# A change to a kernel

A Trainium2 kernel in raw Bass. Each change is traced through the code before it is run; then its result is given, and at the end why.

## The inputs

From the reference program:

~~~python
kernel_name = 'mk_xattn_ffn_d1_seqx_r8_4426e5'
~~~

The reference program's inputs, by name, type and shape:

~~~text
x: float32 [64, 128, 128]
ctx_1024: float32 [64, 120, 128]
mask_BxS2_bf0: bool [64, 120]
L0_xattn_Wq: float32 [128, 128]
L0_xattn_bq: float32 [128]
L0_xattn_Wk: float32 [128, 128]
L0_xattn_bk: float32 [128]
L0_xattn_Wv: float32 [128, 128]
L0_xattn_bv: float32 [128]
L0_xattn_Wo: float32 [128, 128]
L0_xattn_bo: float32 [128]
L0_ffn_Wr: float32 [8, 128]
L0_ffn_W1: float32 [8, 128, 512]
L0_ffn_b1: float32 [8, 512]
L0_ffn_W2: float32 [8, 512, 128]
L0_ffn_b2: float32 [8, 128]
~~~

## The kernel

This version passes the check below. Parts that the changes do not touch are left out, as marked.

~~~python
from contextlib import ExitStack
import concourse.bass as bass
from concourse import mybir
F32 = mybir.dt.float32
F32R = mybir.dt.float32r
U32 = mybir.dt.uint32
I32 = mybir.dt.int32
BF16 = mybir.dt.bfloat16
ALU = mybir.AluOpType
ACT = mybir.ActivationFunctionType
AX = mybir.AxisListType
P = 128
MASKED = -float(2**100)
EPS = 1e-5
class At:
    def __init__(self, pair, parity):
        self.pair, self.parity = pair, parity
# ... lines 18 to 20 left out
    def count(self, each, more=0):
        return self.pair * (2 * each) + (self.parity * each + more)
    def uses(self, each, more=0):
        return self.pair * each + (each + more)
def moe_attention(nc, x, ctx, mask, Wq, bq, Wk, bk, Wv, bv, Wo, bo, Wr, W1, b1, W2, b2, out):
    B, S, D = x.shape
    KL = ctx.shape[1]
    E, _, HID = W1.shape
    H, DH = 16, 8
    G, J = 4, 4
    R = 32
    HI2, MHI, MLO, MSK = 16, 24, 25, 26
    NCH = B // 2
    HC = HID // P
    TB = 512
    NTOK = B * S
    TN = TB // P
    NT = (2 * NTOK + E * (TB - 1)) // TB
    REGION = NTOK + TB
    SPARE = E * REGION
    ROW = D + 4
    NOWHERE = 1 << 20
# ... lines 43 to 48 stand in the diff
        two = lambda name: [sem(f"{name}{k}") for k in range(2)]
        xres = sb("xres", [P, B, D])
        x2s = sb("x2s", [P, N2])
# ... lines 52 to 60 stand in the diff
        qb = [sb(f"qb{k}", [P, 2, G, J, S], F32R) for k in range(2)]
        kb = [sb(f"kb{k}", [P, G, J, K2], F32R) for k in range(2)]
        vs_all = [sb(f"vs{k}", [P, 2, H, R]) for k in range(2)]
        vs = [v[0:KL] for v in vs_all]
        NP = 4
        pt_all = [sb(f"pt{k}", [P, J, S]) for k in range(NP)]
        pt = [p[0:KL] for p in pt_all]
# ... lines 68 to 72 left out
        onT = sb("onT", [P, S])
        wq3 = [sb(f"wq{k}", [P, G, J, R], F32R) for k in ("hi", "lo")]
        wk3 = [sb(f"wk{k}", [P, G, J, R], F32R) for k in ("hi", "lo")]
        wst = ots[1][:].rearrange("p g (j r) -> p g j r", j=J)
        wraw = sb("wraw", [P, 4, D])
        brow = sb("brow", [3, 2, D])
# ... lines 79 to 85 stand in the diff
        keep = sb("keep", [3, 1])
        rowsel = [sb(f"rowsel{k}", [P, 1]) for k in "qk"]
        bvb = sb("bvb", [P, 2, D])
        bob = sb("bob", [P, D])
        ident = sb("ident", [P, P])
        wrT = sb("wrT", [P, E])
        wrraw = sb("wrraw", [E, D])
# ... lines 93 to 104 stand in the diff
        tsum = sb("tsum", [P, 2])
        tinv = sb("tinv", [P, 2])
        tidx = sb("tidx", [P, 2, 8], U32)
# ... lines 108 to 112 left out
        before = sb("before", [P, E], BF16)
# ... lines 114 to 121 left out
        posi = [sb(f"posi{k}", [P, 4], I32) for k in range(2)]
# ... lines 123 to 153 left out
        bank = [st.enter_context(nc.psum_tensor(f"bank{k}", [P, 512], F32)) for k in range(8)]
        wide = bank[0:3]
        scores = bank[3:5]
        heads = bank[5]
        small = bank[6:8]
        w_in, w_in2 = sem("w_in"), sem("w_in2")
        x_in, ctx_in = two("x_in"), two("ctx_in")
        mask_in, mask_f, mask_dram = sem("mask_in"), sem("mask_f"), sem("mask_dram")
        mask_row = two("mask_row")
# ... lines 163 to 169 stand in the diff
        v_full, v_taken = sem("v_full"), sem("v_taken")
        mx_done, nm_full, nm_split = sem("mx_done"), sem("nm_full"), sem("nm_split")
        b_full, exp_done, pv_done = sem("b_full"), sem("exp_done"), sem("pv_done")
        ot_taken, ott_full, rc_done, on_done = sem("ot_taken"), sem("ott_full"), sem("rc_done"), sem("on_done")
        ont_full, ont_taken, wo_full, x1_done = sem("ont_full"), sem("ont_taken"), sem("wo_full"), sem("x1_done")
        x2t_full, x2t_taken, rl_full, rl_taken = sem("x2t_full"), sem("x2t_taken"), sem("rl_full"), sem("rl_taken")
        top_max, top_sub, top_exp, top_chain, routed = (sem(k) for k in ("top_max", "top_sub", "top_exp", "top_chain", "routed"))
        pos_full, pos_taken, pos_chain, pos_done, hot_done, kept = (
            sem(k) for k in ("pos_full", "pos_taken", "pos_chain", "pos_done", "hot_done", "kept"))
        scat, rows2, ids_done = two("scat"), sem("rows2"), sem("ids_done")
        zrow_done, spare_done, b_in = sem("zrow_done"), sem("spare_done"), sem("b_in")
        wraw_in, wsplit, wsave = sem("wraw_in"), sem("wsplit"), sem("wsave")
        cnt_full, tables, tail_done = sem("cnt_full"), sem("tables"), sem("tail_done")
        x_tile, w_tile, y_out = two("x_tile"), two("w_tile"), two("y_out")
        xt_full, xt_hi, xt_lo, id_done = sem("xt_full"), sem("xt_hi"), sem("xt_lo"), sem("id_done")
        h_full, h_hi, h_val, h_lo = sem("h_full"), sem("h_hi"), sem("h_val"), sem("h_lo")
        yt_full, yt_taken, yr_full, yr_taken = sem("yt_full"), sem("yt_taken"), sem("yr_full"), sem("yr_taken")
        y_in, fin_a, fin_b = two("y_in"), sem("fin_a"), sem("fin_b")
        xd = nc.dram_tensor("xd", (SPARE + TB, ROW), F32, kind="Internal").ap()
# ... lines 189 to 191 left out
        out_done = sem("out_done")
# ... lines 193 to 209 left out
        def alone(eng, semaphore, value):
            if not isinstance(value, int):
                value = eng.to_reg(value)
                eng.wait_ge(ident_done, 2)
            eng.wait_ge(semaphore, value)
        def exists(s, back):
            return s is None or 0 <= s + back < NCH
        block = st.enter_context(nc.Block())
        @block.sync
        def _(sp):
# ... lines 220 to 230 left out
            def load(c):
                sp.dma_start(xres[:, bass.ds(c.count(2), 2), :],
                             x[bass.ds(c.count(2), 2), :, :].rearrange("b s d -> s b d")).then_inc(x_in[c.parity], 16)
                sp.dma_start(ctxin[c.parity][:, :, :],
                             ctx[bass.ds(c.count(2), 2), :, :].rearrange("b s d -> s b d")).then_inc(ctx_in[c.parity], 16)
# ... lines 236 to 241 left out
            sp.dma_start(xd[SPARE:SPARE + TB, :].rearrange("(p n) w -> p n w", p=P), zrows[:, :, :]).then_inc(spare_done, 16)
            def slot(s, n):
# ... lines 244 to 250 left out
                if exists(n, 2):
                    c = s + 2
                    if n is None or n >= 0:
# ... lines 254 to 260 stand in the diff
                    load(s + 3)
                if exists(n, 1):
                    c = s + 1
                    for ready, dense, blocks, done in ((2, ks, kb, kblk), (4, qs, qb, qblk)):
                        sp.wait_ge(w_free, c.count(12, ready))
                        if n is not None and n < 1:
                            sp.wait_ge(pool_done, 4)
                        for j in range(J):
                            src, dst = (x[c.parity][R * j:R * j + R] for x in (dense, blocks))
                            if blocks is qb:
                                src, dst = src.rearrange("p b g q -> p (b g) q"), dst.rearrange("p b g j q -> p (b g) j q")
                            sp.dma_start(dst[:, :, j, :].bitcast(F32), src.bitcast(F32)).then_inc(done[c.parity], 16)
                    sp.wait_ge(nm_split, c.count(2, 2))
                    sp.wait_ge(qblk[c.parity], c.uses(64))
# ... lines 275 to 284 left out
            for e in range(E):
                row = sp.value_load(tab_t[0:1, e:e + 1], min_val=0, max_val=SPARE - TB)
                sp.dma_start(xd[bass.ds(row, TB), :].rearrange("(p n) w -> p n w", p=P), zrows[:, :, :]).then_inc(tail_done, 16)
            for k in range(2):
                sp.wait_ge(scat[k], 64 * (NCH // 2))
# ... lines 290 to 332 left out
        def _(pool):
            g = nc.gpsimd
            g.memset(ident[:, :], 0.0).then_inc(ident_done, 1)
# ... lines 336 to 347 left out
            g.memset(zrows[:, :, D:D + 1].bitcast(I32), NOWHERE).then_inc(zrow_done, 1)
            for k in range(2):
                g.memset(rows[k][:, :, :, D:ROW], 0.0).then_inc(kept, 1)
            g.iota(eidx[:, :], [[1, E]], base=0, channel_multiplier=0, allow_small_or_imprecise_dtypes=True).then_inc(kept, 1)
            g.iota(region[:, :], [[REGION, E]], base=0, channel_multiplier=0, allow_small_or_imprecise_dtypes=True).then_inc(kept, 1)
            g.iota(idf[:, :], [[S, 2], [NTOK, 2]], base=0, channel_multiplier=1, allow_small_or_imprecise_dtypes=True).then_inc(kept, 1)
# ... lines 354 to 356 left out
            def slot(s, n):
                if n in WSLOTS:
# ... lines 359 to 361 left out
                        pool.wait_ge(wsave, 16 * e)
                    g.tensor_scalar(wsp[:, 0], hid[:], 1.0, 0.0, ALU.mult, ALU.add).then_inc(wsplit, 1)
                    pool.wait_ge(wsplit, 2 * e + 1)
# ... lines 365 to 378 stand in the diff
                    for b in range(2):
# ... lines 380 to 392 stand in the diff
                    rw = rows[r.parity]
                    g.tensor_scalar(rw[:, :, 1, 0:D], rw[:, :, 0, 0:D], 1.0, 0.0, ALU.mult, ALU.add).then_inc(rows2, 1)
                    g.tensor_scalar(rw[:, :, :, D:D + 1].bitcast(I32).rearrange("p b k a -> p (b k a)"), idf[:, :], 1.0, 0.0, ALU.mult, ALU.add).then_inc(rows2, 1)
# ... lines 396 to 401 stand in the diff
                alone(pool, yr_taken, t.count(1, 1))
                for j in range(TN):
                    g.indirect_dma_start(yd, bass.IndirectOffsetOnAxis(ap=idt[k][:, j:j + 1], axis=0), yrow[k][:, j, :], None,
                                         bounds_check=2 * NTOK - 1, oob_is_err=False).then_inc(y_out[k], 16)
            def tile(t, n):
                k = t.parity
                if n != NT:
                    alone(pool, x_tile[k], t.uses(16))
                    if n is None or n >= 2:
                        alone(pool, y_out[k], t.uses(64, -64))
                    g.tensor_copy(idt[k][:, :], xrow[k][:, :, D:D + 1].bitcast(I32).rearrange("p n a -> p (n a)")).then_inc(id_done, 1)
# ... lines 413 to 418 left out
        def _(dve):
            v = nc.vector
            chain = [0]
            def link(ins):
                chain[0] += 1
                ins.then_inc(dve_chain, 1)
                dve.wait_ge(dve_chain, chain[0])
            def put(ins):
                chain[0] += 1
                ins.then_inc(dve_chain, 1)
            put(v.memset(wst[:], 0.0))
            for k in range(4):
                put(v.memset(bst[k][:], 0.0))
            put(v.memset(mv[:], 1.0))
            put(v.memset(stats[:], 1.0))
# ... lines 434 to 439 stand in the diff
            put(v.memset(bst[0][:, :, :, MSK:MSK + 1], 1.0))
            put(v.memset(bst[1][:, :, :, MHI:MLO + 1], 1.0))
            dve.wait_ge(mask_in, 16)
            v.tensor_copy(maskf[:, :], masku[:, :]).then_inc(mask_f, 1)
            dve.wait_ge(ident_done, 2)
            idv = ident[:, :].rearrange("p (j r) -> p j r", j=J)
            for k, r0 in ((0, 16), (1, 8)):
                put(v.tensor_reduce(rowsel[k][:, :], idv[:, :, r0:r0 + 8], op=ALU.add, axis=AX.XY))
# ... lines 448 to 453 left out
            for k in range(2):
# ... lines 455 to 457 left out
                src = bst[3] if k == 1 else bst[0]
# ... lines 459 to 469 left out
            v.tensor_copy(wrT[:, :], small[0][:, 0:E]).then_inc(prep, 1)
# ... lines 471 to 475 left out
            def normalise(m, first):
                s, k = m
                src = small[0][:, :].rearrange("p (h r) -> p h r", h=H)
                dve.wait_ge(ott_full, s.count(2, k + 1))
                if not first:
                    dve.wait_ge(on_done, s.count(2, k))
                v.reciprocal(rden[:].rearrange("p g j -> p (g j)"), src[:, :, DH]).then_inc(rc_done, 1)
                dve.wait_ge(rc_done, s.count(2, k + 1))
                if not first:
                    dve.wait_ge(ont_full, s.count(2, k))
                v.tensor_tensor(on[:], src[:, :, 0:DH],
                                rden[:].rearrange("p g (j a) -> p (g j) a", a=1).to_broadcast([P, H, DH]),
                                ALU.mult).then_inc(on_done, 1)
            def residual(m):
                s, k = m
                dve.wait_ge(wo_full, s.count(2, k + 1))
                dve.wait_ge(xbo_done, s.count(1, 0 if k < 0 else 1))
                xb = xres[:, bass.ds(s.count(2, k), 1), :].rearrange("p a d -> p (a d)")
                v.tensor_tensor(xb, small[1][:, 0:D], xb, ALU.add).then_inc(x1_done, 1)
# ... lines 495 to 502 stand in the diff
                def unsplit(u):
# ... lines 504 to 530 stand in the diff
                    dve.wait_ge(x_in[f.parity], f.uses(16))
                    todo += [(b, xres[:, bass.ds(f.count(2, b), 1), :]) for b in range(2)]
                if exists(n, -1):
                    dve.wait_ge(x1_done, s.count(2))
                    todo += [(2 + b, xres[:, bass.ds(s.count(2, b - 2), 1), :]) for b in range(2)]
                if todo:
                    if n != -2:
                        dve.wait_ge(ln_done, (s + 2).count(1))
                    for b, src in todo:
                        last = v.bn_stats(stats[:, b, :], src.rearrange("p a d -> p (a d)"))
                    last.then_inc(ln_chain, 1)
                    alone(dve, ln_chain, (s + 2).count(LN, 1))
                    for b, src in todo:
                        last = v.bn_aggr(mv[:, b, :], stats[:, b, :])
                    last.then_inc(ln_chain, 1)
                    dve.wait_ge(ln_chain, (s + 2).count(LN, 2))
                    v.tensor_scalar(ve[:, :], mv[:, :, 1], EPS, None, ALU.add).then_inc(ln_chain, 1)
                def best(u):
                    b, gg = divmod(u, G)
# ... lines 550 to 570 stand in the diff
                        r = s + -1
                        dve.wait_ge(scat[r.parity], r.uses(64, -64))
                        dve.wait_ge(rl_full, s.count(1, -1))
                    for b, src in todo:
                        dst = xn[s.parity][:, b, :] if b < 2 else rows[1 - s.parity][:, b - 2, 0, 0:D]
                        last = v.tensor_scalar(dst, src.rearrange("p a d -> p (a d)"), mv[:, b, 0:1], rstd[:, b:b + 1],
                                               ALU.subtract, ALU.mult)
                    last.then_inc(ln_done, 1)
                if exists(n, -2):
# ... lines 580 to 582 left out
                    v.tensor_tensor(place[:], small[1][:, 16:16 + 2 * E].rearrange("p (b e) -> p b e", b=2),
                                    region[:].rearrange("p (a e) -> p a e", a=1).to_broadcast([P, 2, E]), ALU.add).then_inc(pos_taken, 1)
                    v.tensor_tensor(before[:, :], before[:, :], taken2[:, :], ALU.add).then_inc(pos_chain, 1)
                    dve.wait_ge(pos_taken, r.count(1, 1))
                    for b in range(2):
                        last = v.tensor_tensor(placed[:, 2 * b:2 * b + 2, :], hot[:, b, :, :],
                                               place[:, b:b + 1, :].to_broadcast([P, 2, E]), ALU.mult)
                    last.then_inc(pos_chain, 1)
                    dve.wait_ge(pos_chain, r.count(C, 2))
                    v.tensor_reduce(posf[:, :], placed[:], op=ALU.add, axis=AX.X).then_inc(pos_chain, 1)
                    dve.wait_ge(pos_chain, r.count(C, 3))
                    if exists(n, -4):
# ... lines 595 to 600 stand in the diff
                    normalise((s, 0), n == 0)
                if exists(n, 1):
                    for u in range(4, 8):
                        best(u)
                if exists(n, 0):
                    residual((s, 0))
                if exists(n, -1):
                    alone(dve, rl_full, s.count(1))
# ... lines 609 to 617 left out
                    last.then_inc(rl_taken, 1)
                    v.tensor_tensor(topd[:], top[:], top[:, :, 0:1].to_broadcast([P, 2, E]), ALU.subtract).then_inc(top_sub, 1)
                if exists(n, 1):
                    dve.wait_ge(nm_full, c.count(1, 1))
                    nsrc = small[0][0:J * G * 2, 0:S]
                    v.tensor_scalar(negm[k][:, 0, :], nsrc, -1.0, None, ALU.mult).then_inc(nm_split, 1)
                    dve.wait_ge(nm_split, c.count(2, 1))
                    v.scalar_tensor_tensor(negm[k][:, 1, :], nsrc, -1.0, negm[k][:, 0, :], ALU.mult, ALU.subtract).then_inc(nm_split, 1)
                if exists(n, -1):
                    dve.wait_ge(rl_taken, s.count(1))
                    v.tensor_copy(pick[:, :].rearrange("p (b k) -> p b k", b=2), tidx[:, :, 0:2]).then_inc(top_chain, 1)
                    dve.wait_ge(top_exp, s.count(1))
                    v.tensor_reduce(tsum[:, :], tope[:], op=ALU.add, axis=AX.X).then_inc(top_chain, 1)
# ... lines 631 to 652 left out
            for k, step in enumerate((1, 2, 4)):
                old, new = cum[k], cum[k + 1]
# ... lines 655 to 666 left out
            def lower(t, c):
                dve.wait_ge(h_val, t.count(HC, c + 1))
                v.tensor_tensor(hhl[:, 1, c, :], hid[:, c % 2, :], hhl[:, 0, c, :], ALU.subtract).then_inc(h_lo, 1)
            def lower_x(t):
                dve.wait_ge(xt_hi, t.count(1, 1))
                v.tensor_tensor(xTl[:, :], bank[4][:, :], xTh[:, :], ALU.subtract).then_inc(xt_lo, 1)
            def rows_out(t, first):
                dve.wait_ge(yr_full, t.count(1, 1))
                if not first:
                    dve.wait_ge(y_out[t.parity], t.uses(64, -64))
# ... lines 677 to 688 left out
            def combine(q):
                dve.wait_ge(y_in[q.parity], q.uses(32))
                for i, done in enumerate((fin_a, fin_b)):
                    if i:
                        dve.wait_ge(fin_a, q.count(1, 1))
                    for b in range(TN):
                        xb = xres[:, bass.ds(q.count(TN, b), 1), :].rearrange("p a d -> p (a d)")
                        last = v.scalar_tensor_tensor(xb, yin[i][q.parity][:, b, :],
                                                      prob[:, bass.ds(q.count(TN, b), 1), i:i + 1].rearrange("p a k -> p (a k)"),
                                                      xb, ALU.mult, ALU.add)
                    last.then_inc(done, 1)
            with dve.Fori(0, B // TN // 2) as pair:
                for k in range(2):
                    combine(At(pair, k))
# ... lines 703 to 730 stand in the diff
                            act.wait_ge(pv_done, s.count(8, t - NP + 1))
                        elif n != 0:
# ... lines 733 to 740 stand in the diff
                        act.wait_ge(x2t_full, s.count(1))
                        if n != 1:
                            act.wait_ge(rl_full, s.count(1, -1))
                        a.activation(x2s[:, :], small[0][:, 0:N2], ACT.Copy).then_inc(x2t_taken, 1)
# ... lines 745 to 757 stand in the diff
                act.wait_ge(pv_done, s.count(8, 4 * b + 4))
                if n != 0:
                    act.wait_ge(ott_full, s.count(2, b - 1))
                a.activation(ots[b][:].rearrange("p g q -> p (g q)"), heads[:, :], ACT.Copy).then_inc(ot_taken, 1)
            def take_on(s, k):
                act.wait_ge(ont_full, s.count(2, k + 1))
                if isinstance(s.pair, int) and s.count(2, k) == 0:
                    pass
                else:
                    act.wait_ge(wo_full, s.count(2, k))
                a.activation(onT[:, :], small[1][:, 0:S], ACT.Copy).then_inc(ont_taken, 1)
            slots(act, slot)
            def upper_x(t):
                act.wait_ge(xt_full, t.count(1, 1))
                a.activation(xTh[:, :], bank[4][:, :], ACT.Copy).then_inc(xt_hi, 1)
            def tile(t, n):
# ... lines 774 to 778 left out
                act.wait_ge(w_tile[k], t.uses(32))
# ... lines 780 to 790 left out
                a.activation(yT[:, :], bank[5][:, :], ACT.Identity, bias=btile[k][:, HC:HC + 1]).then_inc(yt_taken, 1)
            tiles(act, tile)
        @block.tensor
        def _(pe):
            t_ = nc.tensor
# ... lines 796 to 798 left out
            t_.transpose(small[0][:, 0:E], wrraw[:, :], ident[0:E, 0:E]).then_inc(wr_T, 1)
            nb = E * (HC + 1)
            t_.transpose(small[0][:, E:E + nb], braw[:, :], ident[0:nb, 0:nb]).then_inc(wr_T, 1)
# ... lines 802 to 809 stand in the diff
                    pe.wait_ge(w_free, 1)
                if u == 0:
                    pe.wait_ge(hl_done, c.count(1, 1))
                    pe.wait_ge(mask_row[k], c.uses(16))
                for gg in range(2):
                    g = 2 * (u % 2) + gg
                    dst = wide[u % 3][:, gg * width:(gg + 1) * width]
                    hi, lo = (w[:, g].rearrange("p j r -> p (j r)") for w in halves)
                    t_.matmul(dst, hi, xcTh[k][:, cols], start=True, stop=False)
                    t_.matmul(dst, hi, xcTl[k][:, cols], start=False, stop=False)
                    t_.matmul(dst, lo, xcTh[k][:, cols], start=False, stop=False)
                    if u < 2:
                        last = t_.matmul(dst, am[0:3, g].rearrange("p j r -> p (j r)"), augx[k][0:3, :], start=False, stop=True)
                    else:
                        last = t_.matmul(dst, am[0:2, g].rearrange("p j r -> p (j r)"), ones2[0:2, :], start=False, stop=True)
                last.then_inc(w_full, 1)
            def values(c, n):
                if n == 0:
                    pe.wait_ge(nm_split, 2)
                elif n != -1:
                    pe.wait_ge(on_done, (c + -1).count(2))
                for b in range(2):
                    last = t_.matmul(small[0][0:KL, b * D:(b + 1) * D],
                                     xcT[c.parity][:, N2 + b * KL:N2 + (b + 1) * KL], wraw[:, 2, :], start=True, stop=True)
                last.then_inc(v_full, 1)
# ... lines 835 to 839 left out
            def turn_on(s, k):
                pe.wait_ge(on_done, s.count(2, k + 1))
                t_.transpose(small[1][:, 0:S], on[:].rearrange("p h d -> p (h d)"), ident[:, :]).then_inc(ont_full, 1)
            def project_out(s, k):
                pe.wait_ge(ont_taken, s.count(2, k + 1))
                t_.matmul(small[1][:, 0:D], onT[:, :], wraw[:, 3, :], start=True, stop=True).then_inc(wo_full, 1)
            def by_query(c, u, n):
                b, g = divmod(u, G)
                if u == 0:
                    pe.wait_ge(kblk[c.parity], c.uses(64))
                pe.wait_ge(w_free, c.count(12, 4 + max(u - 2, 0)))
                t_.matmul(wide[(4 + u) % 3][:, 0:J * KL].rearrange("p (j k) -> p j k", j=J), qs[c.parity][:, b, g, :],
                          kb[c.parity][:, g, :, b * KL:(b + 1) * KL], start=True, stop=True).then_inc(w_full, 1)
            def by_key(s, t, n):
                b, g = divmod(t, G)
                if t == 0:
                    pe.wait_ge(mrow[s.parity], s.uses(128))
# ... lines 857 to 869 left out
            def slot(s, n):
                c = s + 1
                if exists(n, 1):
                    project(c, 0, n)
                if exists(n, -1):
                    if n == NCH:
                        pe.wait_ge(x2t_taken, NCH - 1)
                    else:
                        pe.wait_ge(nm_split, s.count(2, 2))
# ... lines 879 to 904 stand in the diff
                            pe.wait_ge(rl_taken, NCH)
                        pe.wait_ge(top_chain, s.count(6, -6))
                        for b in range(2):
                            dst = small[1][:, 16 + b * E:16 + (b + 1) * E]
                            t_.matmul(dst, tri[:, :], taken[:, b, :], start=True, stop=False)
                            last = t_.matmul(dst, ones[:, :], before[:, :], start=False, stop=b == 0)
# ... lines 911 to 932 stand in the diff
                        pe.wait_ge(on_done, s.count(2, 1 if exists(n, 0) else 0))
                        for b in range(2):
                            last = t_.transpose(small[0][:, b * S:(b + 1) * S], rows[1 - s.parity][:, b, 0, 0:D], ident[:, :])
                        last.then_inc(x2t_full, 1)
                    if exists(n, 0) and t == 6:
# ... lines 938 to 944 stand in the diff
                        last.then_inc(rl_full, 1)
                if exists(n, 1):
                    pe.wait_ge(w_free, c.count(12, 12))
                    if n == -1:
                        pe.wait_ge(v_taken, 1)
                    elif n == 0:
                        pe.wait_ge(on_done, 1)
# ... lines 952 to 972 stand in the diff
            t_.matmul(small[0][:, 0:E], ones[:, :], before[:, :], start=True, stop=True).then_inc(cnt_full, 1)
            def turn_x(t):
                k = t.parity
                pe.wait_ge(x_tile[k], t.uses(16))
# ... lines 977 to 990 left out
            def tile(t, n):
                k = t.parity
                if n == 0:
                    pe.wait_ge(pv_done, 8 * NCH)
                    turn_x(t)
                if n != NT:
                    pe.wait_ge(xt_lo, t.count(1, 1))
                    pe.wait_ge(w_tile[k], t.uses(32))
# ... lines 999 to 1037 left out
~~~

## The check

Each version is built for the chip and then run in the instruction-level simulator with its race detector on. The run must end, and the outputs must be finite and agree with the reference within bounds. A version can fail by a data race, a semaphore race, a deadlock, NaN or inf, wrong values, a read of memory that it has not written, or a refusal by the build. The simulator fills memory that was never written with NaN and refuses most reads of bytes that still belong to an earlier tile.

## Change 1, to the kernel above

~~~diff
--- before.py
+++ after.py
@@ -43,6 +43,7 @@
     SCALE = float(DH) ** -0.5
     N2 = 2 * S
     K2 = 2 * KL
+    KW = 256
     with ExitStack() as st:
         sb = lambda name, shape, dt=F32: st.enter_context(nc.sbuf_tensor(name, shape, dt))
         sem = lambda name: st.enter_context(nc.semaphore(name))
@@ -52,9 +53,9 @@
         ctxin = [sb(f"ctxin{k}", [KL, 2, D]) for k in range(2)]
         xn = [sb(f"xn{k}", [P, 2, D]) for k in range(2)]
         rows = [sb(f"rows{k}", [P, 2, 2, ROW]) for k in range(2)]
-        xcT = [sb(f"xcT{k}", [P, N2 + K2]) for k in range(2)]
-        xcTh = [sb(f"xcTh{k}", [P, N2 + K2], F32R) for k in range(2)]
-        xcTl = [sb(f"xcTl{k}", [P, N2 + K2], F32R) for k in range(2)]
+        xcT = [sb(f"xcT{k}", [P, N2 + KW]) for k in range(2)]
+        xcTh = [sb(f"xcTh{k}", [P, N2 + KW], F32R) for k in range(2)]
+        xcTl = [sb(f"xcTl{k}", [P, N2 + KW], F32R) for k in range(2)]
         part = [sb(f"part{k}", [P, 2 * N2], F32R) for k in range(2)]
         qs = [sb(f"qs{k}", [P, 2, G, S], F32R) for k in range(2)]
         ks = [sb(f"ks{k}", [P, G, K2], F32R) for k in range(2)]
@@ -79,7 +80,7 @@
         bst = [p[0:3].rearrange("p g (j r) -> p g j r", j=J) for p in pt_all]
         augw = part[0][0:3, :].rearrange("p (g j r) -> p g j r", g=G, j=J)
         aug = [sb(f"aug{k}", [3, G, J, R], F32R) for k in "qk"]
-        augx = [sb(f"augx{k}", [3, K2], F32R) for k in range(2)]
+        augx = [sb(f"augx{k}", [3, KW], F32R) for k in range(2)]
         ones2 = sb("ones2", [2, N2], F32R)
         masku = sb("masku", [B, KL], mask.dtype)
         maskf = sb("maskf", [B, KL], F32R)
@@ -93,12 +94,11 @@
         stats = sb("stats", [P, 4, 6])
         mv = sb("mv", [P, 4, 2])
         ve = sb("ve", [P, 4])
-        y0 = sb("y0", [P, 4])
-        y1 = sb("y1", [P, 4])
-        y3 = sb("y3", [P, 4])
-        lnv = sb("lnv", [P, 4])
-        y2 = sb("y2", [P, 4])
-        rstd = sb("rstd", [P, 4])
+        nve = sb("nve", [P, 4])
+        vbits = sb("vbits", [P, 4], I32)
+        ys = [sb(f"y{k}", [P, 4]) for k in range(2)]
+        yy = sb("yy", [P, 4])
+        vyy = sb("vyy", [P, 4])
         top = sb("top", [P, 2, 8])
         topd = sb("topd", [P, 2, 8])
         tope = sb("tope", [P, 2, 8])
@@ -163,7 +163,7 @@
         ident_done, pool_done = sem("ident_done"), sem("pool_done")
         prep = sem("prep")
         wr_T, prep2 = sem("wr_T"), sem("prep2")
-        ln_done, ln_chain, ln_log, ln_act, dve_chain = (sem(k) for k in ("ln_done", "ln_chain", "ln_log", "ln_act", "dve_chain"))
+        ln_done, ln_chain, dve_chain = sem("ln_done"), sem("ln_chain"), sem("dve_chain")
         tx_full, tx_taken, hi_done, hl_done, xbo_done = (sem(k) for k in ("tx_full", "tx_taken", "hi_done", "hl_done", "xbo_done"))
         w_full, w_part, w_free = sem("w_full"), sem("w_part"), sem("w_free")
         qblk, kblk, mrow = two("qblk"), two("kblk"), two("mrow")
@@ -254,7 +254,7 @@
                         sp.wait_ge(w_full, s.count(12, 4))
                     if n is not None and n < 0:
                         sp.wait_ge(prep, 1)
-                    sp.dma_start(augx[c.parity][2:3, :].bitcast(F32).rearrange("a (b k) -> a b k", b=2),
+                    sp.dma_start(augx[c.parity][2:3, 0:K2].bitcast(F32).rearrange("a (b k) -> a b k", b=2),
                                  maskd.bitcast(F32)[bass.ds(c.count(2), 2), :].rearrange("(a b) k -> a b k", a=1)).then_inc(mask_row[c.parity], 16)
                 if exists(n, 3) and n != -2:
                     sp.wait_ge(tx_full, s.count(1, 2))
@@ -365,14 +365,6 @@
                     g.tensor_tensor(wsp[:, 1], hid[:], wsp[:, 0], ALU.subtract).then_inc(wsplit, 1)
                 if exists(n, 2):
                     c = s + 2
-                    k = c.parity
-                    pool.wait_ge(tx_taken, c.count(1, 1))
-                    if n is None or n >= 0:
-                        alone(pool, w_full, s.count(12, 4))
-                    g.tensor_scalar(xcTh[k][:, :], xcT[k][:, :], 1.0, 0.0, ALU.mult, ALU.add).then_inc(hi_done, 1)
-                    alone(pool, hi_done, c.count(1, 1))
-                    g.tensor_tensor(xcTl[k][:, :], xcT[k][:, :], xcTh[k][:, :], ALU.subtract).then_inc(hl_done, 1)
-                if exists(n, 2):
                     if n == -2:
                         pool.wait_ge(w_in2, 48)
                     alone(pool, ln_done, c.count(1, 1))
@@ -380,13 +372,6 @@
                         xb = xres[:, bass.ds(c.count(2, b), 1), :]
                         last = g.tensor_tensor(xb, xb, bob[:, :].rearrange("p (a d) -> p a d", a=1), ALU.add)
                     last.then_inc(xbo_done, 1)
-                if exists(n, -2):
-                    r = s + -2
-                    alone(pool, pos_done, r.count(1, 1))
-                    for bk in range(4):
-                        g.indirect_dma_start(xd, bass.IndirectOffsetOnAxis(ap=posi[r.parity][:, bk:bk + 1], axis=0),
-                                             rows[r.parity][:, bk // 2, bk % 2, :], None,
-                                             bounds_check=SPARE - 1, oob_is_err=False).then_inc(scat[r.parity], 16)
                 if exists(n, -1):
                     r = s + -1
                     alone(pool, ln_done, r.count(1, 4))
@@ -396,6 +381,21 @@
                     alone(pool, rows2, r.count(3, 2))
                     g.tensor_scalar(idf[:, :], idf[:, :], 1.0, float(N2), ALU.mult, ALU.add).then_inc(rows2, 1)
                     alone(pool, rows2, r.count(3, 3))
+                if exists(n, 2):
+                    k = c.parity
+                    pool.wait_ge(tx_taken, c.count(1, 1))
+                    if n is None or n >= 0:
+                        alone(pool, w_full, s.count(12, 4))
+                    g.tensor_scalar(xcTh[k][:, :], xcT[k][:, :], 1.0, 0.0, ALU.mult, ALU.add).then_inc(hi_done, 1)
+                    alone(pool, hi_done, c.count(1, 1))
+                    g.tensor_tensor(xcTl[k][:, :], xcT[k][:, :], xcTh[k][:, :], ALU.subtract).then_inc(hl_done, 1)
+                if exists(n, -2):
+                    r = s + -2
+                    alone(pool, pos_done, r.count(1, 1))
+                    for bk in range(4):
+                        g.indirect_dma_start(xd, bass.IndirectOffsetOnAxis(ap=posi[r.parity][:, bk:bk + 1], axis=0),
+                                             rows[r.parity][:, bk // 2, bk % 2, :], None,
+                                             bounds_check=SPARE - 1, oob_is_err=False).then_inc(scat[r.parity], 16)
             slots(pool, slot)
             def scatter(t):
                 k = t.parity
@@ -434,6 +434,7 @@
             put(v.memset(ones2[:].bitcast(F32), 1.0))
             for k in range(2):
                 put(v.memset(augx[k][:].bitcast(F32), 1.0))
+                put(v.memset(xcT[k][:, N2 + K2:N2 + KW], 0.0))
                 link(v.memset(vs[k][:], 0.0))
                 put(v.memset(vs[k][:, :, :, DH:DH + 1], 1.0))
             put(v.memset(bst[2][:, :, :, MSK:MSK + 1], MASKED))
@@ -495,8 +496,7 @@
             def slot(s, n):
                 c = s + 1
                 k = c.parity
-                LN = 7
-                lnbase = (s + 2).count(LN)
+                LN = 14
                 if exists(n, 1) and (n is None or n >= 1):
                     dve.wait_ge(b_full, s.count(8))
                     dve.wait_ge(pv_done, s.count(8))
@@ -504,27 +504,25 @@
                     dve.wait_ge(w_part, c.count(4, u + 1))
                     gs = slice(2 * (u % 2), 2 * (u % 2) + 2)
                     if u < 2:
-                        views = ks[k][:, gs, :], wide[u % 3][:, 0:2 * K2], part[u % 2][:, 0:2 * K2]
-                        views = (views[0], *(w.rearrange("p (g n) -> p g n", g=2) for w in views[1:]))
+                        views = ks[k][:, gs, :], *(w[:, 0:2 * KW].rearrange("p (g n) -> p g n", g=2)[:, :, 0:K2]
+                                                   for w in (wide[u % 3], part[u % 2]))
                     else:
                         views = qs[k][:, :, gs, :], *(w[:, 0:2 * N2].rearrange("p (g b q) -> p b g q", g=2, b=2)
                                                       for w in (wide[u % 3], part[u % 2]))
                     v.tensor_tensor(*views, ALU.subtract).then_inc(w_free, 1)
-                if exists(n, 1):
-                    unsplit(0)
-                    unsplit(1)
-                if exists(n, -1):
-                    normalise((s, -1), False)
-                if exists(n, 1):
-                    unsplit(2)
-                    unsplit(3)
-                if exists(n, -1):
-                    residual((s, -1))
-                if exists(n, 1):
+                def add_values():
                     dve.wait_ge(v_full, c.count(1, 1))
                     v.tensor_tensor(vs[k][:, :, :, 0:DH].rearrange("p b h d -> p (b h) d"),
                                     small[0][0:KL, 0:2 * D].rearrange("p (b h d) -> p (b h) d", b=2, h=H),
                                     bvb[0:KL].rearrange("p b (h d) -> p (b h) d", h=H), ALU.add).then_inc(v_taken, 1)
+                if exists(n, 1):
+                    unsplit(0)
+                if exists(n, -1):
+                    normalise((s, -1), False)
+                if exists(n, 1):
+                    unsplit(1)
+                if exists(n, -1):
+                    residual((s, -1))
                 todo = []
                 if exists(n, 2):
                     f = s + 2
@@ -550,21 +548,40 @@
                     dve.wait_ge(w_full, c.count(12, 5 + u))
                     v.tensor_reduce(mx[:, :, b, gg], wide[(4 + u) % 3][:, 0:J * KL].rearrange("p (j k) -> p j k", j=J),
                                     op=ALU.max, axis=AX.X).then_inc(w_free, 1)
-                if exists(n, 1):
-                    if n is None or n >= 0:
-                        dve.wait_ge(nm_full, c.count(1))
-                    best(0)
-                    best(1)
+                def newton(k):
+                    if not todo:
+                        return
+                    dve.wait_ge(ln_chain, (s + 2).count(LN, 3 + k))
+                    if k == 0:
+                        v.tensor_scalar(nve[:, :], ve[:, :], -0.5, None, ALU.mult)
+                        last = v.tensor_scalar(vbits[:, :], ve[:, :].bitcast(I32), 1, None, ALU.logical_shift_right)
+                    elif k == 1:
+                        last = v.tensor_scalar(ys[0][:, :].bitcast(I32), vbits[:, :], -1.0, float(0x5F3759DF), ALU.mult, ALU.add)
+                    elif k % 3 == 2:
+                        last = v.tensor_tensor(yy[:, :], ys[(k - 2) // 3 % 2][:, :], ys[(k - 2) // 3 % 2][:, :], ALU.mult)
+                    elif k % 3 == 0:
+                        last = v.tensor_tensor(vyy[:, :], yy[:, :], nve[:, :], ALU.mult)
+                    else:
+                        old, new = (k - 4) // 3 % 2, 1 - (k - 4) // 3 % 2
+                        last = v.scalar_tensor_tensor(ys[new][:, :], vyy[:, :], 1.5, ys[old][:, :], ALU.add, ALU.mult)
+                    last.then_inc(ln_chain, 1)
+                rstd = ys[1]
+                newton(0)
+                if exists(n, 1):
+                    unsplit(2)
+                newton(1)
+                newton(2)
+                newton(3)
+                if exists(n, 1):
+                    unsplit(3)
+                newton(4)
+                newton(5)
+                if exists(n, 1):
+                    add_values()
+                for step in range(6, 11):
+                    newton(step)
                 if todo:
-                    dve.wait_ge(ln_act, (s + 2).count(1, 1))
-                    v.tensor_tensor(y1[:, :], y0[:, :], y0[:, :], ALU.mult).then_inc(ln_chain, 1)
-                    dve.wait_ge(ln_chain, (s + 2).count(LN, 4))
-                    v.tensor_tensor(y2[:, :], y1[:, :], ve[:, :], ALU.mult).then_inc(ln_chain, 1)
-                    dve.wait_ge(ln_chain, (s + 2).count(LN, 5))
-                    v.tensor_scalar(y3[:, :], y2[:, :], -0.5, 1.5, ALU.mult, ALU.add).then_inc(ln_chain, 1)
-                    dve.wait_ge(ln_chain, (s + 2).count(LN, 6))
-                    v.tensor_tensor(rstd[:, :], y3[:, :], y0[:, :], ALU.mult).then_inc(ln_chain, 1)
-                    dve.wait_ge(ln_chain, (s + 2).count(LN, 7))
+                    dve.wait_ge(ln_chain, (s + 2).count(LN, 14))
                     if exists(n, 2) and (n is None or n >= 0):
                         dve.wait_ge(tx_full, s.count(1, 1))
                     if exists(n, -3):
@@ -595,6 +612,10 @@
                         dve.wait_ge(scat[r.parity], r.uses(64, -64))
                     v.tensor_copy(posi[r.parity][:, :], posf[:, :]).then_inc(pos_done, 1)
                 if exists(n, 1):
+                    if n is None or n >= 0:
+                        dve.wait_ge(nm_full, c.count(1))
+                    best(0)
+                    best(1)
                     best(2)
                     best(3)
                 if exists(n, 0):
@@ -703,28 +724,21 @@
         @block.scalar
         def _(act):
             a = nc.scalar
+            def halve(c, u, n):
+                if n == -1 and u == 0:
+                    act.wait_ge(prep, 1)
+                act.wait_ge(w_full, c.count(12, u + 1))
+                if u >= 2:
+                    act.wait_ge(w_free, c.count(12, u - 1))
+                width, used = ((KW, K2), (N2, N2))[u // 2]
+                dst, src = (w[:, 0:2 * width].rearrange("p (g n) -> p g n", g=2)[:, :, 0:used] for w in (part[u % 2], wide[u % 3]))
+                a.activation(dst, src, ACT.Identity, scale=rowsel[1 - u // 2][:, 0:1]).then_inc(w_part, 1)
             def slot(s, n):
                 c = s + 1
                 if exists(n, 1):
-                    for u in range(4):
-                        width = (K2, N2)[u // 2]
-                        if n == -1 and u == 0:
-                            act.wait_ge(prep, 1)
-                        act.wait_ge(w_full, c.count(12, u + 1))
-                        if u >= 2:
-                            act.wait_ge(w_free, c.count(12, u - 1))
-                        a.activation(part[u % 2][:, 0:2 * width], wide[u % 3][:, 0:2 * width],
-                                     ACT.Identity, scale=rowsel[1 - u // 2][:, 0:1]).then_inc(w_part, 1)
-                        if u == 2 and exists(n, -1):
-                            take_on(s, -1)
-                elif exists(n, -1):
-                    take_on(s, -1)
+                    halve(c, 0, n)
+                    halve(c, 1, n)
                 for t in range(8):
-                    if t == 3 and n != NCH + 1:
-                        act.wait_ge(ln_chain, (s + 2).count(7, 3))
-                        a.activation(lnv[:, :], ve[:, :], ACT.Ln).then_inc(ln_log, 1)
-                        act.wait_ge(ln_log, (s + 2).count(1, 1))
-                        a.activation(y0[:, :], lnv[:, :], ACT.Exp, scale=-0.5).then_inc(ln_act, 1)
                     if exists(n, 0):
                         act.wait_ge(b_full, s.count(8, t + 1))
                         if t >= NP:
@@ -733,8 +747,19 @@
                             act.wait_ge(pv_done, s.count(8, t - NP + 1))
                         a.activation(pt[t % NP][:].rearrange("p j q -> p (j q)"), scores[t % 2][0:KL, :], ACT.Exp,
                                      scale=SCALE).then_inc(exp_done, 1)
+                    if t == 0 and exists(n, -1):
+                        take_on(s, -1)
+                    if t in (1, 2) and exists(n, 1):
+                        halve(c, t + 1, n)
                     if t == 4 and exists(n, 0):
                         take_heads(s, 0, n)
+                    if t == 5 and exists(n, 2):
+                        f = s + 2
+                        act.wait_ge(tx_full, f.count(1, 1))
+                        if n is None or n >= 0:
+                            act.wait_ge(hl_done, s.count(1, 1))
+                            act.wait_ge(v_full, s.count(1, 1))
+                        a.activation(xcT[f.parity][:, 0:N2 + K2], small[1][:, 0:N2 + K2], ACT.Copy).then_inc(tx_taken, 1)
                     if t == 6 and exists(n, 0):
                         take_on(s, 0)
                     if t == 6 and exists(n, -1):
@@ -745,13 +770,6 @@
                 if exists(n, -1):
                     act.wait_ge(top_sub, s.count(1))
                     a.activation(tope[:].rearrange("p b e -> p (b e)"), topd[:].rearrange("p b e -> p (b e)"), ACT.Exp).then_inc(top_exp, 1)
-                if exists(n, 2):
-                    f = s + 2
-                    act.wait_ge(tx_full, f.count(1, 1))
-                    if n is None or n >= 0:
-                        act.wait_ge(hl_done, s.count(1, 1))
-                        act.wait_ge(v_full, s.count(1, 1))
-                    a.activation(xcT[f.parity][:, :], small[1][:, 0:N2 + K2], ACT.Copy).then_inc(tx_taken, 1)
                 if exists(n, 0):
                     take_heads(s, 1, n)
             def take_heads(s, b, n):
@@ -802,8 +820,8 @@
             pe.wait_ge(prep, 1)
             def project(c, u, n):
                 k = c.parity
-                halves, cols, am = (((wk3, slice(N2, N2 + K2), aug[1]), (wq3, slice(0, N2), aug[0]))[u // 2])
-                width = (K2, N2)[u // 2]
+                halves, cols, am = (((wk3, slice(N2, N2 + KW), aug[1]), (wq3, slice(0, N2), aug[0]))[u // 2])
+                width = (KW, N2)[u // 2]
                 if n != -1:
                     pe.wait_ge(w_free, c.count(12, u - 2))
                 elif u == 3:
@@ -879,26 +897,24 @@
                     turn_heads(s, -1)
                 if exists(n, 1):
                     project(c, 1, n)
-                    project(c, 2, n)
-                if exists(n, -1):
-                    if n is not None and n >= NCH - 1:
-                        pe.wait_ge(rl_taken, n - 1)
-                    else:
-                        pe.wait_ge(tx_taken, s.count(1, 2))
-                    turn_on(s, -1)
-                if exists(n, 1):
-                    project(c, 3, n)
-                    values(c, n)
-                if exists(n, -1):
-                    project_out(s, -1)
                 if exists(n, 0):
                     by_key(s, 0, n)
                     by_key(s, 1, n)
+                if exists(n, -1):
+                    if exists(n, -2):
+                        pe.wait_ge(rl_taken, s.count(1, -1))
+                    turn_on(s, -1)
                 for t in range(8):
                     if exists(n, 0):
                         weigh(s, t, n)
                         if t < 6:
                             by_key(s, t + 2, n)
+                    if exists(n, -1) and t == 0:
+                        project_out(s, -1)
+                    if exists(n, 1) and t in (0, 1):
+                        project(c, t + 2, n)
+                        if t == 1:
+                            values(c, n)
                     if exists(n, -2) and t == 2:
                         pe.wait_ge(x1_done, s.count(2, 0) if exists(n, -1) else 2 * NCH)
                         if n == NCH + 1:
@@ -911,22 +927,35 @@
                             if b:
                                 last = t_.matmul(dst, ones[:, :], taken[:, 0, :], start=False, stop=True)
                         last.then_inc(pos_full, 1)
-                    if exists(n, 1) and 2 <= t < 6:
-                        by_query(c, 2 * t - 4, n)
-                        by_query(c, 2 * t - 3, n)
+                    if exists(n, 1) and 3 <= t < 7:
+                        by_query(c, 2 * t - 6, n)
+                        by_query(c, 2 * t - 5, n)
                     if exists(n, 0) and t == 4:
                         if exists(n, 1):
                             pe.wait_ge(v_taken, c.count(1, 1))
                         else:
                             pe.wait_ge(on_done, s.count(2))
                         turn_heads(s, 0)
-                    if exists(n, -2) and t == 5:
-                        pe.wait_ge(pos_taken, s.count(1, -1))
+                    if exists(n, 2) and t == 4:
+                        f = s + 2
+                        pe.wait_ge(ln_done, f.count(1, 1))
+                        pe.wait_ge(ctx_in[f.parity], f.uses(16))
+                        if exists(n, -2):
+                            pe.wait_ge(pos_taken, s.count(1, -1))
+                        elif n == 1:
+                            pe.wait_ge(x1_done, 2)
+                        elif n != -2:
+                            pe.wait_ge(tx_taken, n + 2)
+                        for b in range(2):
+                            t_.transpose(small[1][:, b * S:(b + 1) * S], xn[f.parity][:, b, :], ident[:, :])
+                        for b in range(2):
+                            last = t_.transpose(small[1][:, N2 + b * KL:N2 + (b + 1) * KL], ctxin[f.parity][:, b, :], ident[0:KL, 0:KL])
+                        last.then_inc(tx_full, 1)
                     if exists(n, 0) and t == 5:
-                        if n == 0:
-                            pe.wait_ge(tx_taken, 2)
+                        if exists(n, 2):
+                            pe.wait_ge(tx_taken, s.count(1, 3))
                         else:
-                            pe.wait_ge(x1_done, s.count(2))
+                            pe.wait_ge(pos_taken, s.count(1, -1))
                         turn_on(s, 0)
                     if exists(n, -1) and t == 6:
                         pe.wait_ge(ln_done, s.count(1, 3))
@@ -938,7 +967,10 @@
                         project_out(s, 0)
                     if exists(n, -1) and t == 7:
                         pe.wait_ge(x2t_taken, s.count(1))
-                        pe.wait_ge(x1_done, s.count(2, 1 if exists(n, 0) else 0))
+                        if exists(n, 0):
+                            pe.wait_ge(x1_done, s.count(2, 1))
+                        else:
+                            pe.wait_ge(pos_taken, NCH - 1)
                         for b in range(2):
                             last = t_.matmul(small[1][:, b * E:(b + 1) * E], x2s[:, b * S:(b + 1) * S],
                                              wrT[:, :], start=True, stop=True)
@@ -952,21 +984,6 @@
                     else:
                         pe.wait_ge(x2t_taken, s.count(1))
                     t_.transpose(small[0][0:J * G * 2, 0:S], mx[:].rearrange("p j b g -> p (j b g)"), ident[:, :]).then_inc(nm_full, 1)
-                if exists(n, 2):
-                    f = s + 2
-                    pe.wait_ge(ln_done, f.count(1, 1))
-                    pe.wait_ge(ctx_in[f.parity], f.uses(16))
-                    if n == -1:
-                        pe.wait_ge(tx_taken, 1)
-                    elif n == 0:
-                        pe.wait_ge(x1_done, 1)
-                    elif n != -2:
-                        pe.wait_ge(rl_taken, s.count(1))
-                    for b in range(2):
-                        t_.transpose(small[1][:, b * S:(b + 1) * S], xn[f.parity][:, b, :], ident[:, :])
-                    for b in range(2):
-                        last = t_.transpose(small[1][:, N2 + b * KL:N2 + (b + 1) * KL], ctxin[f.parity][:, b, :], ident[0:KL, 0:KL])
-                    last.then_inc(tx_full, 1)
             slots(pe, slot)
             pe.wait_ge(pos_chain, 3 * NCH)
             pe.wait_ge(x2t_taken, NCH)
~~~

### Trace

1. Hunks in order.
- `KW = 256`. `xcT`, `xcTh`, `xcTl` and `augx` widen from K2 to KW columns.
- The buffers `y0`..`rstd` give way to `nve`, `vbits`, `ys`, `yy`, `vyy`. `ln_log` and `ln_act` go.
- SP: the mask row goes to `augx[..][2:3, 0:K2]`.
- Pool: hi/lo split and scatter move to the slot's end.
- DVE: pad memset; LN 7 to 14; `unsplit`, `add_values`, `best`, `newton` reordered.
- ACT: `halve` spread over t; `take_on(s, -1)` at t=0; the `xcT` copy at t=5; Ln/Exp gone.
- PE: projections 2 and 3 at t=0,1, `by_query` at t=3..6, tx transposes at t=4, with new waits on `small[1]`.

2. Are the pad columns written before they are read? Pool reads `xcT[k][:, :]`, all of N2+KW. ACT writes only `0:N2 + K2`. The rest comes from `put(v.memset(xcT[k][:, N2 + K2:N2 + KW], 0.0))`, followed by `link(...)`, which waits for the whole chain count. The later DVE `ln_done` then leads through PE `tx_full` and ACT `tx_taken` to Pool. The order is complete, and later trips leave the zeros in place. `augx` is memset over its full width, and the mask DMA fills 0:K2 of row 2, so the tail holds 1.0.

3. Do the wider matmuls fit? `dst = wide[u % 3][:, gg*256:(gg+1)*256]` ends at 512 fp32, exactly one bank. `part` has 2*N2 = 512 columns with S=128. `halve` and `unsplit` both view `(g n)` with n=256 and cut to 0:K2, so the pad outputs are never consumed. The `xcT` growth is small. The SBUF total cannot be formed, because declarations are left out.

4. Newton counts. `bn_stats`, `bn_aggr` and `ve` give 3; `newton(0..10)` gives 11; the total is 14 = LN. `newton(k)` waits 3+k, just the preceding result. Slots -2..NCH all have `todo`, so (s+2)*14 has no holes; slot NCH+1 returns early. `nve` has no increment of its own, but the `vbits` instruction behind it on the FIFO engine carries one and `nve` is first read at k=3.

5. Newton arithmetic. The shift acts on raw bits, as the Trainium skill's page on DVE scalar operands and raw-bit mode says. Step 1 computes 0x5F3759DF - bits in fp32; at about 1e9 the rounding is tens of units, only a seed error near 1e-5. The output goes to `ys[0]` as int32, below 2^31. k=4 writes ys[1], k=7 ys[0], k=10 ys[1], and `rstd = ys[1]`. The formula (1.5 - 0.5·v·y²)·y is right. Three iterations take 3.4e-2 to about 1.7e-3, 5e-6, then fp32 rounding. `ve` is initialised in all four columns through `mv` memset to 1.0. Next slot's `ys[1]` write comes after the `ln_done` wait.

6. Who owns `small[1]` in a middle slot n? PE order:
- `turn_on(s,-1)` after `rl_taken` n-1, which is the previous slot's rl.
- `project_out` after `ont_taken`; pos after `x1_done` 2n.
- tx after `pos_taken` n-1 (chunk n-2).
- `turn_on(s,0)` after `tx_taken` n+3 (chunk n+2).
- `project_out`, then rl after `x1_done` 2n+1.
Each wait names the last reader.

7. First trips. Slot -1: tx waits `tx_taken` 1. Slot 0: tx waits 2, `turn_on(s,0)` waits 3. Slot 1: `turn_on(s,-1)` has no explicit wait for the slot 0 residual's read. Is it open? `turn_on` waits `on_done` 2, incremented by DVE's `normalise((s,-1))`, which stands after `residual((0,0))` on DVE; the skill's PSUM page calls that queue strict FIFO, and the prior PE wait for `nm_split` 4 also lies behind it. So it is covered. Then tx waits `x1_done` 2, the second residual of chunk 0.

8. Last trips. At NCH-2 and NCH-1 no tx exists, so `turn_on(s,0)` waits `pos_taken` n-1, the count slot n's pos gives. At NCH the rl waits `pos_taken` NCH-1, chunk NCH-2. At NCH+1 pos waits `rl_taken` NCH. All are reachable.

9. `small[0]`: `values` waits `on_done` 2n, the read of head set (s,-1); `turn_heads(s,0)` waits `v_taken` n+2; x2t waits `on_done` 2n+1; nm waits `x2t_taken` n. Nothing overlaps.

10. Does a cycle form? DVE `residual((s,-1))` needs `project_out` at PE t=0, which needs `weigh(0)`, hence exp 0; ACT has it after `halve` 0 and 1. `take_on(s,-1)` needs `turn_on`, which PE issues before the loop and DVE feeds after `unsplit(0)`. ACT `halve(2)` needs `w_free` 12c+1, `halve(3)` 12c+2; DVE gives the latter before the residual. `unsplit(2)`, `unsplit(3)` and `add_values` need PE t=0 and t=1 only.

11. Continuing: `ln_done` n+3 then needs no later PE work, so tx at t=4 can start. `pos_full` comes at t=2, before DVE asks for best(0). by_query 3 needs best 0; by_query 5 needs `w_free` 12c+7, best 2, from by_query 2 at t=4. `normalise((s,0))` follows best(3), whose matmul is at t=4, and `turn_on(s,0)` at t=5 is fed. Best 4..7 end at t=6, before nm. ACT's t=5 copy follows exp 5, whose scores come at t=3. No loop closes.

12. `wide` and `part` reuse. project 0 waits 12c-2 (best 5, wide[0]), project 3 waits 12c+1 (unsplit 0). `halve(0)` is behind project 0, so unsplit 2 of the former chunk is done with part[0].

13. Pool move. bob and row work need `ln_done` n+3, available. hi/lo needs `tx_taken` n+3; old uses of `xcTh` end at `w_full` 12n+4. ACT's overwrite of `xcT` waits `hl_done` n+1 and `v_full` n+1. The scatter of n-2 reads the other `rows` parity; DVE's next write there waits `scat`. In the printed lines `c` is set before the moved block uses it.

14. `xn[f.parity]` is rewritten after `tx_full` n+1, and SP's `load(s+3)` waits `tx_full` n+2, slot n-1's. Both stay correct with tx at t=4.

15. Weighing. No fault was found. The riskiest access is the slot 1 `turn_on` write to `small[1]`, closed by `pe.wait_ge(on_done, s.count(2, k + 1))` behind DVE's residual. Remaining doubt lies in the left-out lines (aliases, SBUF total, an unseen use of a removed name) and the integer immediate of the shift. The forecast is a pass.

Verdict before the run: it passes the check (chance of passing: 82 in 100).

### Result

The version passed the check.

## Why change 1 passed

A near version failed with a data race:

~~~text
PsumBankConflict: PSUM bank conflict (core 0): PE WRITE(bank7) and the earlier DVE READ(bank7) both use PSUM bank 7, partitions 0-31, and nothing orders them: the earlier instruction is DVE instruction #2147 and engine PE is only synchronized with DVE instructions through #2146.
Prior Instruction I-3213 : DVE TensorTensor wait:S[pos_full]>=31 out=[dt.float32@place_set:[[16, 128], [1, 16]]] in=[dt.float32@bank7_set+16:[[512, 128], [1, 16]], dt.float32@region_set:[[8, 128], [0, 2], [1, 8]]] op=AluOpType.add  update:S[pos_taken]++1
[cut]
~~~

From that version to this one:

~~~diff
--- before.py
+++ after.py
@@ -968,5 +968,8 @@
                     if exists(n, -1) and t == 7:
                         pe.wait_ge(x2t_taken, s.count(1))
-                        pe.wait_ge(x1_done, s.count(2, 1 if exists(n, 0) else 0))
+                        if exists(n, 0):
+                            pe.wait_ge(x1_done, s.count(2, 1))
+                        else:
+                            pe.wait_ge(pos_taken, NCH - 1)
                         for b in range(2):
                             last = t_.matmul(small[1][:, b * E:(b + 1) * E], x2s[:, b * S:(b + 1) * S],
~~~

The weak place is the last router matmul, in slot NCH, which writes `small[1]` (bank 7). The message waits on `pos_full` >= 31 and increments `pos_taken`. That fits the position read in slot NCH if NCH is 32, since chunk NCH-2 gives count NCH-1.

In middle slots `pe.wait_ge(x1_done, s.count(2, 1))` suffices: `residual((s, 0))` stands after the `place` add on DVE's in-order queue. In slot NCH that residual does not exist. The near version waited for `s.count(2, 0)`, met by `residual((s, -1))`, before `place`. PE's other late DVE wait, `ln_done` at t == 6, is incremented before `place` too; it is likely the #2146 of the message, with the `place` read #2147. This version's `pe.wait_ge(pos_taken, NCH - 1)` names the read itself.

The kernel before the change had `pe.wait_ge(pos_taken, s.count(1, -1))` at t == 5, which covered slot NCH. At t == 4 and t == 5 the change keeps that wait only in branches that need `exists(n, 2)` or `exists(n, 0)`, so slot NCH depends on the one at t == 7.

The rule comes from the message and the Trainium skill's PSUM page: two engines on one bank and quadrant must be ordered, whichever columns they touch. The page reports a collision error on trn2; the near version on a chip is not run.

The trace in hindsight. Step 8 decided it: "At NCH the rl waits `pos_taken` NCH-1, chunk NCH-2" is the very line the near version lacks, though the step did not say that `x1_done` would fall short there. Step 15 ranked the slot 1 `turn_on` write as riskiest; that write is safely closed by `on_done` 2, and the near failure lay in slot NCH. The recounts hold: LN 14, `w_free` 12c+7 for best 2, `tx_taken` n+3. The pass settles the open doubts about the SBUF total and an unseen use of a removed name, and, for the simulator only, the one about the immediate of the integer shift. Steps 3 and 15 leaned on left-out lines and said so.

To carry over. When a PSUM wait is replaced by one on a later DVE result, check the drain slots where that result no longer exists: the waits there must still show the last DVE read of the bank complete, as a count incremented by that read or by a later compute instruction on DVE's in-order queue does.
